# A change to a kernel

A Trainium2 kernel in Tile for eight cores. Each change is traced through the code before it is run; then its result is given, and at the end why.

## The inputs

From the reference program:

~~~python
kernel_name = 'mk_adaln_attn_ffn_d1_seqx_r4_1d57a6'
~~~

The reference program's inputs, by name, type and shape, before any split over the cores:

~~~text
x: bfloat16 [32, 64, 1024]
cond_128: bfloat16 [32, 128]
fside_S_0: bfloat16 [64]
L0_cond_W0: bfloat16 [128, 128]
L0_cond_b0: bfloat16 [128]
L0_cond_W1: bfloat16 [128, 128]
L0_cond_b1: bfloat16 [128]
L0_cond_W2: bfloat16 [128, 8]
L0_cond_b2: bfloat16 [8]
L0_cond_weight: bfloat16 [8, 64, 64, 1]
L0_cond_bias_k: bfloat16 [8, 64]
L0_attn_Wqkv: bfloat16 [1024, 1088]
L0_attn_Wo: bfloat16 [1024, 1024]
L0_cond2_weight: bfloat16 [64, 16, 9]
L0_cond2_c_weight: bfloat16 [64, 128]
L0_ffn_weight: bfloat16 [1024, 1024]
L0_ffn_lora_A: bfloat16 [8, 1024, 16]
L0_ffn_lora_B: bfloat16 [8, 16, 1024]
L0_ffn_gw1: bfloat16 [32, 1024]
L0_ffn_gb1: bfloat16 [32]
L0_ffn_ln_gamma: bfloat16 [32]
L0_ffn_ln_beta: bfloat16 [32]
L0_ffn_gw2: bfloat16 [8, 32]
L0_ffn_gb2: bfloat16 [8]
~~~

## The kernel

This version passes the check below.

~~~python
import math
import ml_dtypes
import numpy as np
import concourse.bass as bass
from concourse import mybir
from concourse.libnrt import get_dma_mask_from_physical, PhysicalAddress, logical_to_physical_core_id
BF = mybir.dt.bfloat16
F32 = mybir.dt.float32
ACT = mybir.ActivationFunctionType
ALU = mybir.AluOpType
AX = mybir.AxisListType
G8 = [list(range(8))]
def input_shard_spec():
    b8 = ("core_a", "core_b", "hbm")
    return {
        "x": (b8, None, None),
        "cond_128": (b8, None),
        "L0_ffn_weight": (b8, None),
        "L0_ffn_lora_A": (b8, None, None),
    }
def _mask(src, dst):
    return get_dma_mask_from_physical(src, dst)
def _tables():
    f = np.float32
    bf = lambda a: np.asarray(a, f).astype(ml_dtypes.bfloat16)
    eye = np.eye(128, dtype=f)
    NEG = f(-1e30)
    q = np.arange(64)
    k = np.arange(64)
    c = [f(bf(2.0 ** (-(r + 1) / 4.0))) for r in range(4)]
    lbs = np.zeros((128, 2, 128), f)
    rbs = np.zeros((128, 512), f)
    lbt = np.zeros((128, 128), f)
    rbt = np.zeros((128, 2, 512), f)
    for half in range(2):
        o = 64 * half
        for rr in range(2):
            r = 2 * rr + half
            for t2 in range(2):
                for qq in range(63):
                    lbs[o + qq, rr, t2 * 64 + qq] = 1.0
                lbs[o + 63, rr, t2 * 64:(t2 + 1) * 64] = c[r] * 2.0 ** (-t2)
            for t in range(8):
                for kk in range(1, 64):
                    rbt[o + kk, rr, t * 64:(t + 1) * 64] = np.where(kk > q, NEG, 0)
                rbt[o, rr, t * 64:(t + 1) * 64] = c[r] * 2.0 ** (-t)
        for b2 in range(2):
            for tp in range(4):
                col = (b2 * 4 + tp) * 64
                for qq in range(63):
                    rbs[o + qq, col:col + 64] = np.where(k > qq, NEG, 0)
                rbs[o + 63, col:col + 64] = 2.0 ** (-2 * tp) * k
            for kk in range(1, 64):
                lbt[o + kk, b2 * 64 + kk] = 1.0
            lbt[o, b2 * 64:(b2 + 1) * 64] = k
    parts = [-eye, lbs.reshape(128, -1), lbt, rbs, rbt.reshape(128, -1)]
    return bf(np.concatenate(parts, axis=1)), eye
def kernel(tc, ins, outs):
    nc = tc.nc
    out = outs[0]
    tab_np, eye_np = _tables()
    tab_d = nc.inline_tensor(tab_np, name="tab")
    em_np = np.zeros((128, 2, 8), np.float32)
    for i in range(128):
        em_np[i, :, i // 16] = 1.0 / 16.0
    em_d = nc.inline_tensor(em_np.reshape(128, 16), name="emask")
    gm_np = (np.arange(128)[:, None] // 16 == np.arange(4)[None, :]).astype(np.float32)
    e32, e64 = np.eye(32, dtype=np.float32), np.eye(64, dtype=np.float32)
    cen_np = np.tile(e32 - np.float32(1.0 / 32.0), (4, 1))
    id_d = nc.inline_tensor(np.concatenate([cen_np, eye_np, gm_np, np.tile(e32, (4, 1))], axis=1).astype(ml_dtypes.bfloat16), name="eyeb")
    NT = tab_np.shape[1]
    import contextlib
    with contextlib.ExitStack() as st:
        cp = st.enter_context(tc.sbuf_pool(name="cp", bufs=1))
        ps = st.enter_context(tc.psum_pool(name="ps", bufs=8))
        def bank(name="bk"):
            return ps.tile([128, 512], F32, name=name, tag="bk")
        x_sb = cp.tile([128, 2, 1024], BF, name="x_sb")
        emb = cp.tile([4, 128], BF, name="emb")
        w0 = cp.tile([128, 128], BF, name="w0")
        w1 = cp.tile([128, 128], BF, name="w1")
        w2 = cp.tile([128, 8], BF, name="w2")
        bcol = cp.tile([128, 2], BF, name="bcol")
        b2row = cp.tile([128, 8], BF, name="b2row")
        cwt = cp.tile([128, 8, 64], BF, name="cwt")
        biask = cp.tile([128, 2, 64], BF, name="biask")
        idt = cp.tile([128, 196], BF, name="idt")
        tab = cp.tile([128, NT], BF, name="tab")
        emask = cp.tile([128, 16], F32, name="emask")
        wqkv = cp.tile([128, 8, 1088], BF, name="wqkv")
        wo = cp.tile([128, 8, 1024], BF, name="wo")
        wn = cp.tile([128, 1024], BF, name="wn")
        lan = cp.tile([128, 8, 16], BF, name="lan")
        gw1 = cp.tile([32, 1024], BF, name="gw1")
        gsm = cp.tile([128, 64], BF, name="gsm")
        gcolb = cp.tile([128, 4], BF, name="gcolb")
        gw2 = cp.tile([128, 128], BF, name="gw2")
        gb2r = cp.tile([33, 8], BF, name="gb2r")
        lorab = cp.tile([128, 1024], BF, name="lorab")
        wx = cp.tile([128, 2, 4, 16, 9], BF, name="wx")
        wsm = cp.tile([64, 16, 9], BF, name="wsm")
        cwn = cp.tile([128, 128], BF, name="cwn")
        ident = idt[:, 32:160]
        centre = idt[0:32, 0:32]
        fold32 = idt[:, 164:196]
        nident = tab[:, 0:128]
        lbs = tab[:, 128:384].rearrange("p (r m) -> p r m", r=2)
        lbt = tab[:, 384:512]
        rbs = tab[:, 512:1024]
        rbt = tab[:, 1024:2048].rearrange("p (r m) -> p r m", r=2)
        warm = cp.tile([128, 512], BF, name="warm")
        nc.vector.memset(b2row[:], 0.0)
        nc.vector.memset(biask[:], 0.0)
        nc.vector.memset(warm[:], 0.0)
        nc.vector.memset(gw2[:], 0.0)
        nc.vector.memset(gcolb[:], 0.0)
        nc.vector.memset(cwn[64:128, :], 0.0)
        nc.vector.memset(wx[64:128], 0.0)
        nc.scalar.dma_start(out=idt[:], in_=id_d[:, :])
        nc.scalar.dma_start(out=w0[:], in_=ins["L0_cond_W0"][:, :])
        nc.scalar.dma_start(out=w1[:], in_=ins["L0_cond_W1"][:, :])
        cw_src = ins["L0_cond_weight"].rearrange("k o i one -> o k (i one)")
        nc.scalar.dma_start(out=wsm[:], in_=ins["L0_cond2_weight"][:, :, :])
        nc.scalar.dma_start(out=gw1[:], in_=ins["L0_ffn_gw1"][:, :])
        nc.scalar.dma_start(out=cwn[0:64, :], in_=ins["L0_cond2_c_weight"][:, :])
        xs = ins["x"].rearrange("(p b) c h -> p (b c) h", b=2)
        for p in range(2):
            nc.sync.dma_start(out=x_sb[:, p, :], in_=xs[p])
        nc.gpsimd.dma_start(out=emb[:], in_=ins["cond_128"][:, :])
        nc.gpsimd.dma_start(out=bcol[:, 0:1], in_=ins["L0_cond_b0"][:].unsqueeze(1))
        nc.gpsimd.dma_start(out=bcol[:, 1:2], in_=ins["L0_cond_b1"][:].unsqueeze(1))
        nc.gpsimd.dma_start(out=w2[:], in_=ins["L0_cond_W2"][:, :])
        nc.gpsimd.dma_start(out=b2row[0:1, :], in_=ins["L0_cond_b2"][:].unsqueeze(0))
        nc.gpsimd.dma_start(out=cwt[0:64], in_=cw_src)
        nc.gpsimd.dma_start(out=cwt[64:128], in_=cw_src)
        nc.gpsimd.dma_start(out=biask[0:8], in_=ins["L0_cond_bias_k"][:, :].unsqueeze(1).to_broadcast([8, 2, 64]))
        nc.gpsimd.dma_start(out=gw2[0:8, 0:32], in_=ins["L0_ffn_gw2"][:, :])
        wq_src = ins["L0_attn_Wqkv"].rearrange("(t p) n -> t p n", p=128)
        for t in range(8):
            nc.sync.dma_start(out=wqkv[:, t, :], in_=wq_src[t])
        nc.sync.dma_start(out=tab[:], in_=tab_d[:, :])
        nc.sync.dma_start(out=wn[:], in_=ins["L0_ffn_weight"][:, :])
        la_src = ins["L0_ffn_lora_A"].rearrange("e (jt j s) r -> j (e jt) s r", jt=2, s=4)
        for jt in range(2):
            nc.sync.dma_start(out=lan[:, 4 * jt:4 * jt + 4, :], in_=la_src[:, jt])
        nc.sync.dma_start(out=gsm[:], in_=ins["fside_S_0"][:].unsqueeze(0).to_broadcast([128, 64]))
        nc.sync.dma_start(out=gcolb[0:32, 0:1], in_=ins["L0_ffn_gb1"][:].unsqueeze(1))
        nc.sync.dma_start(out=gcolb[0:32, 1:2], in_=ins["L0_ffn_ln_gamma"][:].unsqueeze(1))
        nc.sync.dma_start(out=gcolb[0:32, 2:3], in_=ins["L0_ffn_ln_beta"][:].unsqueeze(1))
        nc.sync.dma_start(out=gb2r[32:33, :], in_=ins["L0_ffn_gb2"][:].unsqueeze(0))
        wo_src = ins["L0_attn_Wo"].rearrange("(t p) n -> p t n", p=128)
        for t in range(0, 8, 2):
            nc.sync.dma_start(out=wo[:, t:t + 2, :], in_=wo_src[:, t:t + 2, :])
        nc.sync.dma_start(out=lorab[:], in_=ins["L0_ffn_lora_B"].rearrange("e r o -> (e r) o"))
        nc.sync.dma_start(out=emask[:], in_=em_d[:, :])
        ones = cp.tile([128, 128], BF, name="ones")
        nc.vector.memset(ones[:], 1.0)
        j32 = cp.tile([128, 128], BF, name="j32")
        nc.vector.memset(j32[:], 0.0)
        nc.vector.memset(j32[0:32, 0:32], 1.0 / 32.0)
        epsc = cp.tile([32, 1], F32, name="epsc")
        nc.vector.memset(epsc[:], 1e-5)
        bd = [cp.tile([128, 128], BF, name=f"bd{p}") for p in range(2)]
        for p in range(2):
            nc.vector.memset(bd[p][:], 0.0)
        cw = cp.tile([128, 12, 4, 32], BF, name="cw")
        nc.vector.memset(cw[:], 0.0)
        x1p = [cp.tile([128, 4, 258], BF, name=f"x1p{p}") for p in range(2)]
        for p in range(2):
            nc.vector.memset(x1p[p][:, :, 0:1], 0.0)
            nc.vector.memset(x1p[p][:, :, 257:258], 0.0)
        pwm = bank()
        for _ in range(8):
            nc.tensor.matmul(pwm[:], lhsT=warm[:, 0:128], rhs=warm[:], start=True, stop=True)
        cbias = cp.tile([128, 256], F32, name="cbias")
        cbh = cp.tile([128, 64], BF, name="cbh")
        wxv = wx[:].rearrange("p b g i k -> p (b g i) k")
        ctx_w = cp.tile([128, 64], BF, name="ctx_w")
        gw1T = cp.tile([128, 352], BF, name="gw1T")
        nc.vector.memset(gw1T[:, 256:352], 0.0)
        gcol = cp.tile([128, 16], F32, name="gcol")
        nc.vector.memset(gcol[:], 0.0)
        ctS = cp.tile([128, 9, 32], BF, name="ctS")
        rctx = cp.tile([128, 4, 64], BF, name="rctx")
        def conv_operands():
            pcw = bank()
            nc.tensor.matmul(pcw[:, 288:352], lhsT=cwn[:], rhs=ident[:, 0:64], start=True, stop=True)
            for k in range(9):
                nc.tensor.matmul(pcw[:, 32 * k:32 * k + 32], lhsT=wxv[:, :, k], rhs=fold32, start=True, stop=True)
            nc.scalar.copy(out=ctS[:], in_=pcw[:, 0:288].rearrange("p (k o) -> p k o", o=32))
            nc.scalar.copy(out=ctx_w[:], in_=pcw[:, 288:352])
        def gate_operands():
            pg = bank()
            gv = gw1[:].rearrange("n (jt j s) -> n jt s j", jt=2, s=4)
            for kt in range(8):
                nc.tensor.matmul(pg[:, kt * 32:(kt + 1) * 32], lhsT=gv[:, kt // 4, kt % 4, :], rhs=centre, start=True, stop=True)
            return pg
        def operands_pool():
            for s in range(4):
                nc.gpsimd.tensor_copy(out=cw[:, s:s + 9, s, :], in_=ctS[:])
            nc.gpsimd.tensor_tensor(out=rctx[:], in0=ctx_w[:].unsqueeze(1).to_broadcast([128, 4, 64]),
                                    in1=embT[:].unsqueeze(2).to_broadcast([128, 4, 64]), op=ALU.mult)
        def operands_late():
            pbc = bank()
            nc.tensor.matmul(pbc[:, 0:256], lhsT=ones[:], rhs=rctx[:].rearrange("p b o -> p (b o)"), start=True, stop=True)
            nc.tensor.matmul(pbc[:, 256:257], lhsT=idt[:, 0:128], rhs=gcolb[:, 0:1], start=True, stop=True)
            nc.tensor.matmul(pbc[:, 264:272], lhsT=gw2[:], rhs=ident[:, 0:8], start=True, stop=True)
            nc.vector.tensor_tensor(out=cbias[:].rearrange("p (b o) -> p b o", b=4), in0=pbc[:, 0:256].rearrange("p (b o) -> p b o", b=4),
                                    in1=gsm[:].unsqueeze(1).to_broadcast([128, 4, 64]), op=ALU.add)
            nc.vector.tensor_scalar(out=cbh[:], in0=cbias[:, 192:256], scalar1=1.0 / 32.0, scalar2=None, op0=ALU.mult)
            nc.vector.tensor_copy(out=gcol[0:32, 0:1], in_=pbc[0:32, 256:257])
            nc.vector.tensor_copy(out=gcol[0:32, 8:16], in_=pbc[0:32, 264:272])
        xT = cp.tile([128, 2, 8, 128], BF, name="xT")
        ssum = cp.tile([128, 1088], BF, name="ssum")
        sA = cp.tile([128, 1088], BF, name="sA")
        embT = cp.tile([128, 4], BF, name="embT")
        bcolf = cp.tile([128, 2], F32, name="bcolf")
        h0 = cp.tile([128, 4], BF, name="h0")
        h1 = cp.tile([128, 4, 64], BF, name="h1")
        att = cp.tile([128, 2, 8], F32, name="att")
        amax = cp.tile([128, 2], F32, name="amax")
        asum = cp.tile([128, 2], F32, name="asum")
        pr = cp.tile([128, 2, 8, 64], F32, name="pr")
        aggT = cp.tile([128, 2, 128], BF, name="aggT")
        aggbB = cp.tile([128, 256], BF, name="aggbB")
        aggbc = cp.tile([128, 2], BF, name="aggbc")
        btmp = cp.tile([128, 2, 8], F32, name="btmp")
        xw = cp.tile([128, 2, 8, 128], BF, name="xw")
        xwk = cp.tile([128, 2, 4, 32], BF, name="xwk")
        xwv = cp.tile([128, 2, 32], BF, name="xwv")
        sk4 = cp.tile([128, 4, 32], BF, name="sk4")
        qT = cp.tile([128, 8, 256], BF, name="qT")
        kT = cp.tile([128, 256], BF, name="kT")
        v = cp.tile([128, 2, 32], BF, name="v")
        wtr = cp.tile([128, 8, 144], BF, name="wtr")
        hc = [cp.tile([128, 128], F32, name=f"hc{p}") for p in range(2)]
        call = cp.tile([128, 16], BF, name="call")
        XW = []
        def xtrans(p, q):
            px = bank()
            for u in range(4):
                t = 4 * q + u
                nc.tensor.matmul(px[:, 128 * u:128 * u + 128], lhsT=x_sb[:, p, t * 128:(t + 1) * 128], rhs=ident, start=True, stop=True)
            dst, src = xT[:, p, 4 * q:4 * q + 4, :], px[:].rearrange("p (u n) -> p u n", u=4)
            if p:
                nc.scalar.copy(out=dst, in_=src)
            else:
                nc.vector.tensor_copy(out=dst, in_=src)
        def xwmm(t, p, h):
            nc.tensor.matmul(XW[p][h][:], lhsT=xT[:, p, t, :], rhs=wqkv[:, t, 512 * h:512 * h + 512], start=(t == 0), stop=(t == 7))
        def xwt(t):
            for p in range(2):
                for h in range(2):
                    xwmm(t, p, h)
        def evac_xw(h, p):
            dst = xw[:, p, 4 * h:4 * h + 4, :]
            src = XW[p][h][:].rearrange("p (m n) -> p m n", m=4)
            if p:
                nc.vector.tensor_copy(out=dst, in_=src)
            else:
                nc.scalar.copy(out=dst, in_=src)
        def colsum(out, a, t, eng):
            with nc.allow_low_precision("bf16 column sums"):
                eng.tensor_tensor(out=out[:], in0=a, in1=wqkv[:, t, :], op=ALU.add)
        def mix_products(p):
            if p:
                for k in range(8):
                    nc.scalar.activation(out=pr[:, 1, k, :], in_=cwt[:, k, :], func=ACT.Copy, scale=att[:, 1, k:k + 1])
            else:
                nc.vector.tensor_tensor(out=pr[:, 0], in0=cwt[:], in1=att[:, 0, :].unsqueeze(2).to_broadcast([128, 8, 64]), op=ALU.mult)
        def mix_sums(p):
            nc.vector.tensor_tensor(out=pr[:, p, 0:4], in0=pr[:, p, 0:4], in1=pr[:, p, 4:8], op=ALU.add)
            nc.vector.tensor_tensor(out=pr[:, p, 0:2], in0=pr[:, p, 0:2], in1=pr[:, p, 2:4], op=ALU.add)
            for b in range(2):
                sl = slice(64 * b, 64 * b + 64)
                nc.vector.tensor_tensor(out=bd[p][sl, sl], in0=pr[sl, p, 0, :], in1=pr[sl, p, 1, :], op=ALU.add)
        ET = mybir.EngineType
        with tc.manual_schedule(engines={ET.Activation, ET.PE, ET.DVE, ET.Pool}):
            for p in range(2):
                nc.vector.memset(hc[p][:], 0.0)
                nc.vector.memset(hc[p][32:33, :], 1.0)
            nc.vector.memset(call[:], 0.0)
            nc.scalar.preload_act_table_set("gelu_and_others")
            xtrans(0, 0)
            xtrans(1, 0)
            pt = bank()
            nc.tensor.matmul(pt[:, 0:4], lhsT=emb[:], rhs=ident[0:4, 0:4], start=True, stop=True)
            nc.vector.tensor_copy(out=embT[:], in_=pt[:, 0:4])
            xtrans(0, 1)
            xtrans(1, 1)
            nc.scalar.copy(out=bcolf[:], in_=bcol[:])
            nc.tensor.matmul(pt[:, 8:12], lhsT=w0[:], rhs=embT[:], start=True, stop=True)
            nc.scalar.activation(out=h0[:], in_=pt[:, 8:12], func=ACT.Gelu, bias=bcolf[:, 0:1])
            for b in range(2):
                nc.vector.tensor_tensor(
                    out=wx[0:64, b].rearrange("p g i k -> p g (i k)"), in0=wsm[:].rearrange("p i k -> p (i k)").unsqueeze(1).to_broadcast([64, 4, 144]),
                    in1=idt[0:64, 160:164].unsqueeze(2).to_broadcast([64, 4, 144]), op=ALU.mult)
            XW.extend([[bank() for h in range(2)] for p in range(2)])
            xwt(0)
            pg = gate_operands()
            nc.tensor.matmul(pt[:, 16:20], lhsT=w1[:], rhs=h0[:], start=True, stop=True)
            nc.scalar.activation(out=h1[:], in_=pt[:, 16:20].unsqueeze(2).to_broadcast([128, 4, 64]), func=ACT.Gelu, bias=bcolf[:, 1:2])
            nc.scalar.preload_act_table_set("natural_log_exp_and_others")
            xwt(1)
            pl = bank()
            for p in range(2):
                lh = h1[:, 2 * p:2 * p + 2, :].rearrange("p a o -> p (a o)")
                nc.tensor.matmul(pl[:, 8 * p:8 * p + 8], lhsT=ones[:], rhs=b2row[:], start=True, stop=False)
                nc.tensor.matmul(pl[:, 8 * p:8 * p + 8], lhsT=lh, rhs=w2[:], start=False, stop=True)
            plv = pl[:, 0:16].rearrange("p (a k) -> p a k", a=2)
            nc.vector.tensor_reduce(out=amax[:], in_=plv, axis=AX.X, op=ALU.max)
            nc.vector.tensor_tensor(out=att[:], in0=plv, in1=amax[:].unsqueeze(2).to_broadcast([128, 2, 8]), op=ALU.subtract)
            nc.scalar.activation(out=att[:], in_=att[:], func=ACT.Exp)
            nc.scalar.copy(out=gw1T[:, 0:256], in_=pg[:, 0:256])
            nc.vector.tensor_reduce(out=asum[:], in_=att[:], axis=AX.X, op=ALU.add)
            nc.vector.reciprocal(out=asum[:], in_=asum[:])
            nc.vector.tensor_tensor(out=att[:], in0=att[:], in1=asum[:].unsqueeze(2).to_broadcast([128, 2, 8]), op=ALU.mult)
            conv_operands()
            for t in range(1, 4):
                colsum(sA, wqkv[:, 0, :] if t == 1 else sA[:], t, nc.gpsimd)
            operands_pool()
            xwt(2)
            mix_products(1)
            mix_products(0)
            mix_sums(0)
            xwt(3)
            nc.tensor.matmul(pl[:, 16:24], lhsT=biask[:].rearrange("p b o -> p (b o)"), rhs=ident[:, 0:8], start=True, stop=True)
            nc.vector.tensor_tensor(out=btmp[:], in0=att[:], in1=pl[:, 16:24].unsqueeze(1).to_broadcast([128, 2, 8]), op=ALU.mult)
            with nc.allow_low_precision("bf16 bias"):
                nc.vector.tensor_reduce(out=aggbc[:], in_=btmp[:], axis=AX.X, op=ALU.add)
            xwt(4)
            colsum(ssum, wqkv[:, 4, :], 5, nc.vector)
            mix_sums(1)
            xwt(5)
            xwt(6)
            colsum(ssum, ssum[:], 6, nc.vector)
            pa = bank()
            for p in range(2):
                nc.tensor.matmul(pa[:, 128 * p:128 * p + 128], lhsT=bd[p][:], rhs=ident, start=True, stop=True)
            for p in range(2):
                nc.tensor.matmul(pa[:, 256 + 128 * p:256 + 128 * p + 128], lhsT=aggbc[:, p:p + 1].to_broadcast([128, 128]), rhs=ident, start=True, stop=True)
            nc.scalar.copy(out=aggT[:], in_=pa[:, 0:256].rearrange("p (a n) -> p a n", a=2))
            nc.scalar.copy(out=aggbB[:], in_=pa[:, 256:512])
            colsum(ssum, ssum[:], 7, nc.vector)
            for p in range(2):
                xwmm(7, p, 0)
                evac_xw(0, p)
            with nc.allow_low_precision("bf16 column sums"):
                nc.vector.tensor_tensor(out=ssum[:], in0=ssum[:], in1=sA[:], op=ALU.add)
            nc.gpsimd.tensor_copy(out=sk4[:], in_=ssum[:, 1024:1056].unsqueeze(1).to_broadcast([128, 4, 32]))
            nc.gpsimd.tensor_copy(out=wtr[:, :, 128:144], in_=lan[:])
            nc.gpsimd.tensor_copy(out=gcol[0:32, 1:3], in_=gcolb[0:32, 1:3])
            nc.gpsimd.tensor_copy(out=gcol[32:33, 8:16], in_=gb2r[32:33, :])
            XKV = bank()
            for p in range(2):
                for t in range(8):
                    nc.tensor.matmul(XKV[:, 64 * p:64 * p + 64], lhsT=xT[:, p, t, :], rhs=wqkv[:, t, 1024:1088], start=(t == 0), stop=(t == 7))
            xkv = XKV[:, 0:128].rearrange("p (a n) -> p a n", a=2)
            nc.scalar.copy(out=xwk[:], in_=xkv[:, :, 0:32].unsqueeze(2).to_broadcast([128, 2, 4, 32]))
            nc.scalar.copy(out=xwv[:], in_=xkv[:, :, 32:64])
            for p in range(2):
                xwmm(7, p, 1)
                evac_xw(1, p)
            Q = {}
            def mix_q(m2):
                Q[m2] = bank()
                for u in range(2):
                    m = 2 * m2 + u
                    for p in range(2):
                        nc.tensor.matmul(Q[m2][:, 256 * u + 128 * p:256 * u + 128 * p + 128], lhsT=xw[:, p, m, :], rhs=aggT[:, p, :], start=(u == 0 and p == 0), stop=False, skip_group_check=True)
            def bias_q(m2):
                for u in range(2):
                    m = 2 * m2 + u
                    nc.tensor.matmul(Q[m2][:, 256 * u:256 * u + 256], lhsT=ssum[:, m * 128:(m + 1) * 128], rhs=aggbB[:], start=False, stop=True, skip_group_check=True)
                dst = qT[:, 2 * m2:2 * m2 + 2, :]
                src = Q[m2][:].rearrange("p (u n) -> p u n", u=2)
                if m2 % 2:
                    nc.scalar.copy(out=dst, in_=src)
                else:
                    nc.vector.tensor_copy(out=dst, in_=src)
            mix_q(0)
            mix_q(1)
            bias_q(0)
            bias_q(1)
            pk = bank()
            for p in range(2):
                nc.tensor.matmul(pk[:, 128 * p:128 * p + 128], lhsT=xwk[:, p].rearrange("p a d -> p (a d)"), rhs=aggT[:, p, :], start=(p == 0), stop=False, skip_group_check=True)
            nc.tensor.matmul(pk[:, 0:256], lhsT=sk4[:].rearrange("p a d -> p (a d)"), rhs=aggbB[:], start=False, stop=True, skip_group_check=True)
            for p in range(2):
                o = pk[:, 256 + p * 32:256 + (p + 1) * 32]
                nc.tensor.matmul(o, lhsT=aggT[:, p, :], rhs=xwv[:, p, :], start=True, stop=False)
                nc.tensor.matmul(o, lhsT=aggbB[:, 128 * p:128 * p + 128], rhs=ssum[:, 1056:1088], start=False, stop=True)
            nc.scalar.activation(out=kT[:], in_=pk[:, 0:256], func=ACT.Copy, scale=1.0 / math.sqrt(32.0))
            nc.vector.tensor_copy(out=v[:], in_=pk[:, 256:320].rearrange("p (a d) -> p a d", a=2))
            for m2 in range(2, 4):
                mix_q(m2)
                bias_q(m2)
        mx = [cp.tile([128, 4, 8], BF, name=f"mx{p}") for p in range(2)]
        PT = [[cp.tile([128, 512], BF, name=f"PT{p}{r}") for r in range(4)] for p in range(2)]
        atT = cp.tile([128, 8, 4, 64], BF, name="atT")
        Tb = [None, None]
        Sb = [None, None]
        def score_bias(p, r):
            if r == 0:
                Sb[p] = [bank() for _ in range(4)]
            hs = slice(64 * (r % 2), 64 * (r % 2) + 64)
            nc.tensor.matmul(Sb[p][r][:], lhsT=lbs[hs, r // 2, :], rhs=rbs[hs, :], start=True, stop=False, skip_group_check=True)
        def scores(p, rset):
            for b2 in range(2):
                b = 2 * p + b2
                for tp in range(4):
                    for t2 in range(2):
                        for r in rset:
                            rs = slice(32 * r, 32 * r + 32)
                            c0 = (b2 * 4 + tp) * 64
                            nc.tensor.matmul(
                                Sb[p][r][64 * t2:64 * t2 + 64, c0:c0 + 64],
                                lhsT=qT[rs, 2 * tp + t2, b * 64:(b + 1) * 64],
                                rhs=kT[rs, b * 64:(b + 1) * 64], start=False, stop=True, skip_group_check=True,
                                tile_position=(32 * r, 64 * t2))
            for r in rset:
                nc.vector.tensor_reduce(out=mx[p][:, r, :], in_=Sb[p][r][:].rearrange("q (g k) -> q g k", k=64), axis=AX.X, op=ALU.max)
        def scoresT(p, rset):
            if 0 in rset:
                Tb[p] = [bank() for _ in range(4)]
            for r in rset:
                hs = slice(64 * (r % 2), 64 * (r % 2) + 64)
                nc.tensor.matmul(Tb[p][r][:], lhsT=lbt[hs, :], rhs=rbt[hs, r // 2, :], start=True, stop=False, skip_group_check=True)
            for b2 in range(2):
                b = 2 * p + b2
                for r in rset:
                    rs = slice(32 * r, 32 * r + 32)
                    nc.tensor.matmul(
                        Tb[p][r][64 * b2:64 * b2 + 64, :], lhsT=kT[rs, b * 64:(b + 1) * 64],
                        rhs=qT[rs, :, b * 64:(b + 1) * 64], start=False, stop=False, skip_group_check=True,
                        tile_position=(32 * r, 64 * b2))
        def probs(p, r):
            for tp in range(4):
                for b2 in range(2):
                    g = b2 * 4 + tp
                    lh = mx[p][:, r, g:g + 1].to_broadcast([128, 64])
                    nc.tensor.matmul(Tb[p][r][64 * b2:64 * b2 + 64, tp * 128:(tp + 1) * 128], lhsT=lh, rhs=nident, start=False, stop=True, skip_group_check=True, tile_position=(0, 64 * b2))
            nc.scalar.activation(out=PT[p][r][:], in_=Tb[p][r][:], func=ACT.Exp)
        DO = {}
        def pv(p, is_v, rset):
            if (p, is_v) not in DO:
                DO[p, is_v] = [bank() for b2 in range(2)]
            dst = DO[p, is_v]
            for r in rset:
                for b2 in range(2):
                    hs = slice(64 * b2, 64 * b2 + 64)
                    os_ = slice(32 * r, 32 * r + 32)
                    lh = v[hs, p, :] if is_v else ones[hs, 0:32]
                    nc.tensor.matmul(dst[b2][os_, :], lhsT=lh, rhs=PT[p][r][hs, :], start=True, stop=True, tile_position=(64 * b2, 32 * r))
        def normalise(p):
            D, O = DO[p, False], DO[p, True]
            ld = [cp.tile([128, 512], F32, name=f"ld{p}{b2}") for b2 in range(2)]
            rc = [cp.tile([128, 512], F32, name=f"rc{p}{b2}") for b2 in range(2)]
            for b2 in range(2):
                nc.scalar.activation(out=ld[b2][:], in_=D[b2][:], func=ACT.Ln)
                nc.scalar.activation(out=rc[b2][:], in_=ld[b2][:], func=ACT.Exp, scale=-1.0)
            for b2 in range(2):
                nc.vector.tensor_tensor(
                    out=atT[:, :, 2 * p + b2, :], in0=O[b2][:].rearrange("p (t q) -> p t q", q=64),
                    in1=rc[b2][:].rearrange("p (t q) -> p t q", q=64), op=ALU.mult)
        x2T = cp.tile([128, 8, 4, 64], BF, name="x2T")
        x2f = x2T[:].rearrange("p k b o -> p k (b o)")
        pw = {}
        def outproj(p, h, lo, hi):
            if lo == 0:
                pw[p, h] = bank()
            for t in range(lo, hi):
                nc.tensor.matmul(pw[p, h][:], lhsT=atT[:, t, 2 * p:2 * p + 2, :], rhs=wo[:, t, 512 * h:512 * h + 512], start=(t == 0), stop=(t == 7))
            if hi == 8:
                nc.vector.tensor_tensor(
                    out=x1p[p][:, :, 1 + 128 * h:129 + 128 * h].rearrange("p s j -> p j s"),
                    in0=pw[p, h][:].rearrange("p (j s) -> p j s", s=4),
                    in1=x_sb[:, p, 512 * h:512 * h + 512].rearrange("p (j s) -> p j s", s=4), op=ALU.add)
        C = {}
        def conv(p, jt):
            C[p] = [bank() for _ in range(4)]
            by_act = (2, 3) if p else ()
            for pi in range(12):
                l = pi - 4
                sh, dj = l % 4, l // 4
                for blk in range(4):
                    bs = slice(32 * blk, 32 * blk + 32)
                    a = 1 + dj + 128 * jt
                    nc.tensor.matmul(
                        C[p][blk][:, jt * 128:(jt + 1) * 128], lhsT=x1p[p][bs, sh, a:a + 128],
                        rhs=cw[bs, pi, :, :], start=(pi == 0), stop=(pi == 11 and blk not in by_act), tile_position=(32 * blk, 0))
            for blk in by_act:
                bs = slice(32 * blk, 32 * blk + 32)
                h = blk % 2
                nc.tensor.matmul(
                    C[p][blk][:, jt * 128:(jt + 1) * 128], lhsT=ones[bs, :],
                    rhs=cbh[bs, 32 * h:32 * h + 32].unsqueeze(1).to_broadcast([32, 4, 32]), start=False, stop=True, tile_position=(32 * blk, 0))
            for blk in range(4):
                b, h = 2 * p + blk // 2, blk % 2
                dst = x2T[:, 4 * jt:4 * jt + 4, b, 32 * h:32 * h + 32]
                src = C[p][blk][:, 128 * jt:128 * jt + 128].rearrange("p (k o) -> p k o", o=32)
                if blk in by_act:
                    nc.scalar.copy(out=dst, in_=src)
                else:
                    nc.vector.tensor_tensor(out=dst, in0=src, in1=cbias[:, b * 64 + 32 * h:b * 64 + 32 * h + 32].unsqueeze(1).to_broadcast([128, 4, 32]), op=ALU.add)
        m8 = cp.tile([128, 2, 8], F32, name="m8")
        oh = cp.tile([128, 2, 2, 8], BF, name="oh")
        G = [None, None]
        V = [None, None]
        sqs = [None, None]
        def gate_h(p, lo, hi):
            if lo == 0:
                G[p] = bank()
            for kt in range(lo, hi):
                nc.tensor.matmul(G[p][:, 0:128], lhsT=gw1T[:, 32 * kt:32 * kt + 128], rhs=x2f[:, kt, 128 * p:128 * p + 128], start=(kt == 0), stop=(kt == 7))
        def gate_var(p):
            sq = cp.tile([128, 128], BF, name=f"sq{p}")
            nc.scalar.activation(out=sq[:], in_=G[p][:, 0:128], func=ACT.Square, bias=gcol[:, 0:1])
            nc.vector.tensor_scalar(out=hc[p][0:32, :], in0=G[p][0:32, 0:128], scalar1=gcol[0:32, 0:1], scalar2=gcol[0:32, 1:2], op0=ALU.add, op1=ALU.mult)
            sqs[p] = sq
        def gate_norm(p):
            rs = cp.tile([32, 128], F32, name=f"rs{p}")
            V[p] = bank()
            nc.tensor.matmul(V[p][:, 0:128], lhsT=j32[:], rhs=sqs[p][:], start=True, stop=True)
            nc.scalar.activation(out=rs[:], in_=V[p][0:32, 0:128], func=ACT.Ln, bias=epsc[:])
            nc.scalar.activation(out=rs[:], in_=rs[:], func=ACT.Exp, scale=-0.5)
            nc.vector.tensor_tensor(out=hc[p][0:32, :], in0=hc[p][0:32, :], in1=rs[:], op=ALU.mult)
            nc.vector.tensor_scalar(out=hc[p][0:32, :], in0=hc[p][0:32, :], scalar1=gcol[0:32, 2:3], scalar2=0.0, op0=ALU.add, op1=ALU.max)
        def gate_top(p):
            nc.tensor.matmul(V[p][:, 128:136], lhsT=hc[p][:], rhs=gcol[:, 8:16], start=True, stop=True)
            nc.vector.max(out=m8[:, p, :], in_=V[p][:, 128:136])
            nc.vector.tensor_tensor(out=oh[:, p], in0=V[p][:, 128:136].unsqueeze(1).to_broadcast([128, 2, 8]),
                                    in1=m8[:, p, 0:2].unsqueeze(2).to_broadcast([128, 2, 8]), op=ALU.is_equal)
        ge = cp.tile([128, 2], F32, name="ge")
        g12 = cp.tile([128, 2, 2], F32, name="g12")
        wtok = cp.tile([128, 2, 2, 8, 16], BF, name="wtok")
        tk = cp.tile([128, 2, 2, 128], F32, name="tk")
        tmpT = cp.tile([128, 256], F32, name="tmpT")
        L = [None, None]
        def lora_down(p, lo, hi):
            if lo == 0:
                L[p] = bank()
            ts = slice(128 * p, 128 * p + 128)
            for kt in range(lo, hi):
                nc.tensor.matmul(L[p][:, 0:128], lhsT=wA[:, kt].rearrange("p e r -> p (e r)"), rhs=x2f[:, kt, ts], start=(kt == 0), stop=(kt == 7))
            if hi == 8:
                nc.scalar.copy(out=tmpT[:, ts], in_=L[p][:, 0:128])
        def token_gates(p):
            nc.vector.tensor_tensor(out=ge[:, p:p + 1], in0=m8[:, p, 1:2], in1=m8[:, p, 0:1], op=ALU.subtract)
            nc.scalar.activation(out=ge[:, p:p + 1], in_=ge[:, p:p + 1], func=ACT.Exp)
            nc.vector.tensor_scalar(out=g12[:, p, 0:1], in0=ge[:, p:p + 1], scalar1=1.0, scalar2=None, op0=ALU.add)
            nc.vector.reciprocal(out=g12[:, p, 0:1], in_=g12[:, p, 0:1])
            nc.vector.tensor_tensor(out=g12[:, p, 1:2], in0=ge[:, p:p + 1], in1=g12[:, p, 0:1], op=ALU.mult)
        def token_weights(p, eng):
            for k in range(2):
                eng.tensor_tensor(out=wtok[:, p, k], in0=oh[:, p, k, :].unsqueeze(2).to_broadcast([128, 8, 16]),
                                  in1=g12[:, p, k:k + 1].unsqueeze(2).to_broadcast([128, 8, 16]), op=ALU.mult)
        def weighted_down(p):
            pwt = bank()
            for k in range(2):
                nc.tensor.matmul(pwt[:, 128 * k:128 * k + 128], lhsT=wtok[:, p, k].rearrange("p e r -> p (e r)"), rhs=ident, start=True, stop=True)
            nc.vector.tensor_tensor(out=tk[:, p], in0=pwt[:, 0:256].rearrange("p (k n) -> p k n", k=2),
                                    in1=tmpT[:, 128 * p:128 * p + 128].unsqueeze(1).to_broadcast([128, 2, 128]), op=ALU.mult)
        F = {}
        def ffn(p, h, lo, hi):
            if lo == 0:
                F[p, h] = bank()
            for kt in range(lo, hi):
                nc.tensor.matmul(F[p, h][:], lhsT=x2f[:, kt, 128 * p:128 * p + 128], rhs=wall[:, 4 * h:4 * h + 4, kt, 0:128], start=(kt == 0), stop=False)
        cnt = cp.tile([1, 16], BF, name="cnt")
        def counts():
            pcn = bank()
            for p in range(2):
                nc.tensor.matmul(pcn[:, 0:16], lhsT=ones[:], rhs=oh[:, p].rearrange("t k e -> t (k e)"), start=(p == 0), stop=(p == 1))
            nc.vector.tensor_copy(out=cnt[:], in_=pcn[0:1, 0:16])
        wall = cp.tile([128, 8, 8, 144], BF, name="wall")
        wnv = wn[:].rearrange("n (jt j s) -> n jt s j", jt=2, s=4)
        with tc.manual_schedule(engines={mybir.EngineType.PE}):
            for r in range(4):
                score_bias(0, r)
            scores(0, range(4))
            scoresT(0, range(4))
            probs(0, 0)
            probs(0, 1)
            score_bias(1, 0)
            score_bias(1, 1)
            probs(0, 2)
            scores(1, (0, 1))
            probs(0, 3)
            score_bias(1, 2)
            score_bias(1, 3)
            scores(1, (2, 3))
            pv(0, False, range(4))
            pv(0, True, range(4))
            normalise(0)
            scoresT(1, (0, 1))
            probs(1, 0)
            probs(1, 1)
            scoresT(1, (2, 3))
            probs(1, 2)
            probs(1, 3)
            for jt in range(2):
                ptr = bank()
                for s in range(4):
                    nc.tensor.matmul(ptr[:, s * 128:(s + 1) * 128], lhsT=wnv[:, jt, s, :], rhs=ident, start=True, stop=True)
                nc.vector.tensor_copy(out=wtr[:, 4 * jt:4 * jt + 4, 0:128], in_=ptr[:].rearrange("p (s n) -> p s n", s=4))
        with tc.collective(replica_groups=G8, shared_outs=[wall[:]], sems=1) as cc:
            inc = cc.remote_dma_broadcast_einops(wall[:], wtr[:], remote_sem=cc.sems[0], repeat="R p k n -> S p R k n")
            cc.wait_inc(cc.sems[0], inc, acquire=[wall[:]])
        wA = cp.tile([128, 8, 8, 16], BF, name="wA")
        nc.gpsimd.tensor_copy(out=wA[:].rearrange("p k e r -> p e k r"), in_=wall[:, :, :, 128:144])
        with tc.manual_schedule(engines={mybir.EngineType.PE}):
            outproj(0, 0, 0, 5)
            pv(1, False, range(4))
            pv(1, True, range(4))
            normalise(1)
            outproj(0, 0, 5, 8)
            outproj(0, 1, 0, 8)
            operands_late()
            outproj(1, 0, 0, 8)
            conv(0, 0)
            conv(0, 1)
            outproj(1, 1, 0, 8)
            gate_h(0, 0, 8)
            gate_var(0)
            conv(1, 0)
            conv(1, 1)
            gate_norm(0)
            gate_h(1, 0, 4)
            lora_down(0, 0, 4)
            gate_h(1, 4, 8)
            gate_var(1)
            lora_down(0, 4, 8)
            gate_norm(1)
            gate_top(0)
            ffn(0, 0, 0, 5)
            gate_top(1)
            token_gates(0)
            token_weights(0, nc.gpsimd)
            ffn(0, 0, 5, 7)
            counts()
            ffn(0, 0, 7, 8)
            weighted_down(0)
            token_gates(1)
            ffn(0, 1, 0, 2)
        with tc.collective(replica_groups=G8, shared_outs=[call[0:8, :]], sems=1) as cc:
            inc = cc.remote_dma_broadcast_einops(call[0:8, :], cnt[:], remote_sem=cc.sems[0], repeat="R p n -> S (R p) n")
            cc.wait_inc(cc.sems[0], inc, acquire=[call[0:8, :]])
        alw = cp.tile([128, 16], F32, name="alw")
        al = cp.tile([128, 2], F32, name="al")
        tw = cp.tile([128, 2, 128], BF, name="tw")
        ob = cp.tile([128, 2, 1024], BF, name="ob")
        def finish(p, h):
            nc.tensor.matmul(F[p, h][:], lhsT=tw[:, p, :], rhs=lorab[:, 512 * h:512 * h + 512], start=False, stop=True)
            n = 256 if h == 0 else 512
            for lo in range(512 * h, 512 * h + 512, n):
                nc.vector.tensor_tensor(
                    out=ob[:, p, lo:lo + n].rearrange("p (j s) -> p j s", s=4),
                    in0=F[p, h][:, lo - 512 * h:lo - 512 * h + n].rearrange("p (j s) -> p j s", s=4),
                    in1=x1p[p][:, :, 1 + lo // 4:1 + (lo + n) // 4].rearrange("p s j -> p j s"), op=ALU.add)
        with tc.manual_schedule(engines={mybir.EngineType.PE, mybir.EngineType.DVE}):
            pca = bank()
            nc.tensor.matmul(pca[:, 0:16], lhsT=ones[:], rhs=call[:], start=True, stop=True)
            nc.vector.scalar_tensor_tensor(out=alw[:], in0=pca[:, 0:16], scalar=768.0, in1=emask[:], op0=ALU.is_le, op1=ALU.mult)
            nc.vector.tensor_reduce(out=al[:], in_=alw[:].rearrange("p (k e) -> p k e", k=2), axis=AX.X, op=ALU.add)
            ffn(0, 1, 2, 6)
            def allow(p):
                nc.vector.tensor_scalar(out=tk[:, p, 0, :], in0=tk[:, p, 0, :], scalar1=al[:, 0:1], scalar2=None, op0=ALU.mult)
                nc.vector.scalar_tensor_tensor(out=tw[:, p, :], in0=tk[:, p, 1, :], scalar=al[:, 1:2], in1=tk[:, p, 0, :], op0=ALU.mult, op1=ALU.add)
            allow(0)
            token_weights(1, nc.vector)
            finish(0, 0)
            ffn(0, 1, 6, 8)
            finish(0, 1)
            lora_down(1, 0, 8)
            weighted_down(1)
            allow(1)
            ffn(1, 0, 0, 8)
            finish(1, 0)
            ffn(1, 1, 0, 8)
            finish(1, 1)
        rec = cp.tile([128, 7, 2, 1024], BF, name="rec")
        chunks = [(0, 0, 64, 0, 256), (0, 64, 128, 0, 256), (0, 0, 128, 256, 512), (0, 0, 128, 512, 768),
                  (0, 0, 128, 768, 1024), (1, 0, 128, 0, 256), (1, 0, 128, 256, 512), (1, 0, 128, 512, 1024)]
        ov = out.rearrange("(R a b) c n -> a (b c) R n", R=8, a=2)
        with tc.collective(replica_groups=G8, shared_outs=[rec[:]], sems=len(chunks)) as cc:
            for arm in tc.SwitchCoreId([mybir.EngineType.Pool, mybir.EngineType.SP], n=256):
                rank = arm.logical % 8
                root = arm.logical - rank
                me = logical_to_physical_core_id(arm.logical, arm.node_id_4 & 1, trn_type="TRN2")
                if rank:
                    pd = logical_to_physical_core_id(root, arm.node_id_4 & 1, trn_type="TRN2")
                    pa = PhysicalAddress.from_phys(pd)
                    for i, (p, a, z, lo, hi) in enumerate(chunks):
                        hs = slice(lo, hi)
                        cc.remote_dma(rec[a:z, rank - 1, p, hs], ob[a:z, p, hs], remote_sem=cc.sems[i],
                                      pid=pa.pnc, routing_id=pa.rid, dma_engine_mask=_mask(me, pd))
                else:
                    cc.wait_entry_barrier(synchronizes=[])
                    phys = [logical_to_physical_core_id(root + r, arm.node_id_4 & 1, trn_type="TRN2") for r in range(8)]
                    n = sum(bin(_mask(q, me)).count("1") for q in phys[1:])
                    own = {0: [(0, 0), (0, 1)], 5: [(1, 0)], 6: [(1, 1)]}
                    for i, (p, a, z, lo, hi) in enumerate(chunks):
                        hs = slice(lo, hi)
                        for op, h in own.get(i, []):
                            ho = slice(512 * h, 512 * h + 512)
                            nc.sync.dma_start(out=ov[op][:, 0, ho], in_=ob[:, op, ho])
                        cc.wait_inc(cc.sems[i], n, acquire=[rec[a:z, :, p, hs]])
                        nc.sync.dma_start(out=ov[p][a:z, 1:8, hs], in_=rec[a:z, :, p, hs])
~~~

## The check

Each version is built for the chip and then run in the instruction-level simulator with its race detector on. The run must end, and the outputs must be finite and agree with the reference within bounds. A version can fail by a data race, a semaphore race, a deadlock, NaN or inf, wrong values, a read of memory that it has not written, or a refusal by the build. The simulator fills memory that was never written with NaN and refuses most reads of bytes that still belong to an earlier tile. Tile gives a tile its slot at its first write; tiles of one tag take their slots in the order in which the code first writes them, while other ready work may be reordered; a deadlock over slots is found when the kernel is built. The race detector takes semaphore waits and drains, with what follows from them, as order. Queue order serves between TensorE's matmuls and transposes, except in the row-tile case below; on another engine it does not order a compute instruction's write after an earlier compute instruction's read, whatever the distance. It also counts as data races, when nothing orders them, two engines on one PSUM bank and 32-partition quadrant, reads included; two matmuls from different row tiles of one tiling mode into one bank and quadrant; and two Pool instructions in which different Q7 cores both read or both write the same 16 partitions, the cores being counted from each operand's start partition. A wait on an engine's compute instruction covers its earlier compute instructions. Most reads of SBUF or PSUM bytes last written under another tensor's name are refused, padding included.

## Change 1, to the kernel above

~~~diff
--- before.py
+++ after.py
@@ -60,10 +60,6 @@
     out = outs[0]
     tab_np, eye_np = _tables()
     tab_d = nc.inline_tensor(tab_np, name="tab")
-    em_np = np.zeros((128, 2, 8), np.float32)
-    for i in range(128):
-        em_np[i, :, i // 16] = 1.0 / 16.0
-    em_d = nc.inline_tensor(em_np.reshape(128, 16), name="emask")
     gm_np = (np.arange(128)[:, None] // 16 == np.arange(4)[None, :]).astype(np.float32)
     e32, e64 = np.eye(32, dtype=np.float32), np.eye(64, dtype=np.float32)
     cen_np = np.tile(e32 - np.float32(1.0 / 32.0), (4, 1))
@@ -86,7 +82,6 @@
         biask = cp.tile([128, 2, 64], BF, name="biask")
         idt = cp.tile([128, 196], BF, name="idt")
         tab = cp.tile([128, NT], BF, name="tab")
-        emask = cp.tile([128, 16], F32, name="emask")
         wqkv = cp.tile([128, 8, 1088], BF, name="wqkv")
         wo = cp.tile([128, 8, 1024], BF, name="wo")
         wn = cp.tile([128, 1024], BF, name="wn")
@@ -152,7 +147,6 @@
         for t in range(0, 8, 2):
             nc.sync.dma_start(out=wo[:, t:t + 2, :], in_=wo_src[:, t:t + 2, :])
         nc.sync.dma_start(out=lorab[:], in_=ins["L0_ffn_lora_B"].rearrange("e r o -> (e r) o"))
-        nc.sync.dma_start(out=emask[:], in_=em_d[:, :])
         ones = cp.tile([128, 128], BF, name="ones")
         nc.vector.memset(ones[:], 1.0)
         j32 = cp.tile([128, 128], BF, name="j32")
@@ -534,7 +528,7 @@
         ge = cp.tile([128, 2], F32, name="ge")
         g12 = cp.tile([128, 2, 2], F32, name="g12")
         wtok = cp.tile([128, 2, 2, 8, 16], BF, name="wtok")
-        tk = cp.tile([128, 2, 2, 128], F32, name="tk")
+        tk = cp.tile([128, 2, 2, 128], BF, name="tk")
         tmpT = cp.tile([128, 256], F32, name="tmpT")
         L = [None, None]
         def lora_down(p, lo, hi):
@@ -555,10 +549,12 @@
             for k in range(2):
                 eng.tensor_tensor(out=wtok[:, p, k], in0=oh[:, p, k, :].unsqueeze(2).to_broadcast([128, 8, 16]),
                                   in1=g12[:, p, k:k + 1].unsqueeze(2).to_broadcast([128, 8, 16]), op=ALU.mult)
-        def weighted_down(p):
+        def weigh_mm(p):
             pwt = bank()
             for k in range(2):
                 nc.tensor.matmul(pwt[:, 128 * k:128 * k + 128], lhsT=wtok[:, p, k].rearrange("p e r -> p (e r)"), rhs=ident, start=True, stop=True)
+            return pwt
+        def weigh_mul(p, pwt):
             nc.vector.tensor_tensor(out=tk[:, p], in0=pwt[:, 0:256].rearrange("p (k n) -> p k n", k=2),
                                     in1=tmpT[:, 128 * p:128 * p + 128].unsqueeze(1).to_broadcast([128, 2, 128]), op=ALU.mult)
         F = {}
@@ -620,60 +616,62 @@
             outproj(1, 0, 0, 8)
             conv(0, 0)
             conv(0, 1)
-            outproj(1, 1, 0, 8)
+            outproj(1, 1, 0, 4)
             gate_h(0, 0, 8)
             gate_var(0)
+            outproj(1, 1, 4, 8)
+            gate_norm(0)
             conv(1, 0)
             conv(1, 1)
-            gate_norm(0)
+        with tc.manual_schedule(engines={ET.PE, ET.DVE, ET.Activation, ET.Pool}):
             gate_h(1, 0, 4)
-            lora_down(0, 0, 4)
+            gate_top(0)
             gate_h(1, 4, 8)
             gate_var(1)
-            lora_down(0, 4, 8)
-            gate_norm(1)
-            gate_top(0)
-            ffn(0, 0, 0, 5)
-            gate_top(1)
+            lora_down(0, 0, 8)
             token_gates(0)
             token_weights(0, nc.gpsimd)
-            ffn(0, 0, 5, 7)
+            gate_norm(1)
+            ffn(0, 0, 0, 4)
+            pwt0 = weigh_mm(0)
+            gate_top(1)
+            ffn(0, 0, 4, 6)
             counts()
-            ffn(0, 0, 7, 8)
-            weighted_down(0)
+            weigh_mul(0, pwt0)
             token_gates(1)
+            ffn(0, 0, 6, 8)
             ffn(0, 1, 0, 2)
         with tc.collective(replica_groups=G8, shared_outs=[call[0:8, :]], sems=1) as cc:
             inc = cc.remote_dma_broadcast_einops(call[0:8, :], cnt[:], remote_sem=cc.sems[0], repeat="R p n -> S (R p) n")
             cc.wait_inc(cc.sems[0], inc, acquire=[call[0:8, :]])
-        alw = cp.tile([128, 16], F32, name="alw")
         al = cp.tile([128, 2], F32, name="al")
-        tw = cp.tile([128, 2, 128], BF, name="tw")
+        tw = cp.tile([128, 2, 2, 128], BF, name="tw")
         ob = cp.tile([128, 2, 1024], BF, name="ob")
         def finish(p, h):
-            nc.tensor.matmul(F[p, h][:], lhsT=tw[:, p, :], rhs=lorab[:, 512 * h:512 * h + 512], start=False, stop=True)
+            for k in range(2):
+                nc.tensor.matmul(F[p, h][:], lhsT=tw[:, p, k, :], rhs=lorab[:, 512 * h:512 * h + 512], start=False, stop=(k == 1))
             n = 256 if h == 0 else 512
             for lo in range(512 * h, 512 * h + 512, n):
                 nc.vector.tensor_tensor(
                     out=ob[:, p, lo:lo + n].rearrange("p (j s) -> p j s", s=4),
                     in0=F[p, h][:, lo - 512 * h:lo - 512 * h + n].rearrange("p (j s) -> p j s", s=4),
                     in1=x1p[p][:, :, 1 + lo // 4:1 + (lo + n) // 4].rearrange("p s j -> p j s"), op=ALU.add)
-        with tc.manual_schedule(engines={mybir.EngineType.PE, mybir.EngineType.DVE}):
+        with tc.manual_schedule(engines={ET.PE, ET.DVE, ET.Activation}):
             pca = bank()
-            nc.tensor.matmul(pca[:, 0:16], lhsT=ones[:], rhs=call[:], start=True, stop=True)
-            nc.vector.scalar_tensor_tensor(out=alw[:], in0=pca[:, 0:16], scalar=768.0, in1=emask[:], op0=ALU.is_le, op1=ALU.mult)
-            nc.vector.tensor_reduce(out=al[:], in_=alw[:].rearrange("p (k e) -> p k e", k=2), axis=AX.X, op=ALU.add)
+            for k in range(2):
+                nc.tensor.matmul(pca[:, k:k + 1], lhsT=call[:, 8 * k:8 * k + 8].unsqueeze(2).to_broadcast([128, 8, 16]), rhs=ones[:, 0:1], start=True, stop=True)
+            nc.vector.tensor_scalar(out=al[:], in0=pca[:, 0:2], scalar1=768.0, scalar2=1.0 / 16.0, op0=ALU.is_le, op1=ALU.mult)
             ffn(0, 1, 2, 6)
             def allow(p):
-                nc.vector.tensor_scalar(out=tk[:, p, 0, :], in0=tk[:, p, 0, :], scalar1=al[:, 0:1], scalar2=None, op0=ALU.mult)
-                nc.vector.scalar_tensor_tensor(out=tw[:, p, :], in0=tk[:, p, 1, :], scalar=al[:, 1:2], in1=tk[:, p, 0, :], op0=ALU.mult, op1=ALU.add)
+                nc.vector.tensor_scalar(out=tw[:, p, 0, :], in0=tk[:, p, 0, :], scalar1=al[:, 0:1], scalar2=None, op0=ALU.mult)
+                nc.scalar.activation(out=tw[:, p, 1, :], in_=tk[:, p, 1, :], func=ACT.Copy, scale=al[:, 1:2])
             allow(0)
             token_weights(1, nc.vector)
             finish(0, 0)
             ffn(0, 1, 6, 8)
             finish(0, 1)
             lora_down(1, 0, 8)
-            weighted_down(1)
+            weigh_mul(1, weigh_mm(1))
             allow(1)
             ffn(1, 0, 0, 8)
             finish(1, 0)
~~~

### Trace

1. Hunks, in the diff's order.
   - `em_np`, `em_d`, the tile `emask` and its load on the sync queue go.
   - `tk` turns from F32 to BF.
   - `weighted_down` splits into `weigh_mm` (one bank, two matmuls) and `weigh_mul` (DVE).
   - In the third PE block `outproj(1,1)` is cut at t=4, and `gate_norm(0)` moves before `conv(1,0)`.
   - A new block with PE, DVE, Activation and Pool in written order starts at `gate_h(1, 0, 4)`. The gate, lora, ffn and count calls inside are reshuffled.
   - `alw` goes; `tw` becomes [128,2,2,128]; `finish` runs two closing matmuls.
   - The last block adds Activation. `pca` now takes two one-column matmuls, `al` one `tensor_scalar`, and `allow` one DVE and one ScalarE instruction.

2. Removed names. `emask` was read only by the old `scalar_tensor_tensor`, and `alw` only by the old reduce; both readers are gone. Both call sites of `weighted_down` are rewritten. `ET = mybir.EngineType` is set before the first manual block in the same function, so the new blocks find it. The removed DMA takes its only consumer with it. `tk` shrinks by 1024 bytes per partition, `tw` grows by 512, and `emask` and `alw` go, so space falls.

3. Does the new count give the same `al`? The stationary operand is `call[:, 8 * k:8 * k + 8].unsqueeze(2).to_broadcast([128, 8, 16])`. Its column m = 16e + r holds `call[:, 8k+e]`, and the moving operand is `ones[:, 0:1]`. So `pca[m, k]` is the sum over all partitions of `call[:, 8k + m//16]`. For k=0, m=0 that is expert 0; m=63 gives expert 3; for k=1, m=127 it is column 15. The old code took all 16 sums on each partition and kept the column with e = i//16 at weight 1/16. The new one computes (sum <= 768) times 1/16 directly. The results are equal, and the row order (e r) matches `lorab` and `wtok`.

4. Is anything in that read unwritten? `nc.vector.memset(call[:], 0.0)` covers 128 rows, and the collective writes rows 0 to 7 under the same name with `acquire=[call[0:8, :]]`. `ones` is a full memset. The two matmuls write columns 0 and 1, and the DVE reads exactly `pca[:, 0:2]`. The second `start=True` clears the bank's bits, not its data, as the Trainium skill's PSUM page states, and column 0 is already final.

5. Operand legality in that matmul. Both operands are BF in SBUF. The output is [128,1] F32 at 4-byte offsets. A three-dimensional stationary operand already occurs in `lhsT=atT[:, t, 2 * p:2 * p + 2, :]`, though there the two free dims merge, while [8 step 1][16 step 0] does not merge. Step 0 occurs in `mx[...].to_broadcast([128, 64])`. The Trainium skill describes an operand as a start plus step/count pairs, which can express both steps. Whether weight loading narrows the form is not shown by any printed line; this stays a small residue.

6. `tensor_scalar` with `op0=ALU.is_le, op1=ALU.mult`: one PSUM input, two immediates, F32 output in SBUF. One PSUM tensor input is within the VectorE rule.

7. `allow`. For k=0 the DVE writes `tw[:, p, 0, :]` from `tk[:, p, 0, :]`. For k=1 ScalarE writes `tw[:, p, 1, :]` with `scale=al[:, 1:2]`, an F32 [128,1] pointer, the form `mix_products` uses. The two outputs are disjoint. `al` is written by DVE and read by ScalarE, a tracked cross-engine dependency. Copy is in every table set by the Trainium skill's ScalarE page, so the active table cannot break it.

8. `finish`. F starts with `start=(kt == 0), stop=False`, eight kt matmuls accumulate, then k=0 adds with stop False and k=1 with stop True. The sum of the two products equals the old single product with `tw = tk0*al0 + tk1*al1`. Rounding: `tk` in BF is one rounding per term, while multiplying by 0 or 1/16 is exact; the former `tw` was rounded to BF once as well. No meaningful loss follows.

9. Split `outproj(1,1)`. t=0..3 opens `pw[1,1]` with start at t=0; `gate_h(0, 0, 8)` then uses another bank; t=4..7 closes, and `hi == 8` evacuates into `x1p[1]` columns 129 to 256. `conv(1,0)` reads up to column 2+127 = 129, and it comes after. Two open groups in different banks do not clear each other.

10. Live banks in tag "bk" (8 slots), in written order.
   - `pw11` 1, `G0` 2; `gate_var(0)` drops it to 1; `outproj(1,1,4,8)` to 0.
   - `gate_norm(0)` opens V0: 1. `conv(1,0)` takes four: 5, then back to 1. `conv(1,1)` does the same.
   - `gate_h(1,0,4)`: 2. `gate_top(0)` ends V0: 1. `gate_var(1)`: 0.
   - L0: 1, then 0. V1: 1. F00: 2. `pwt0`: 3. `gate_top(1)` ends V1: 2. `pcn`: 3, then 2. `weigh_mul` ends `pwt0`: 1. F01: 2.
   - Last block: `pca` 3, then 2; `finish(0,0)` 1; `finish(0,1)` 0.
   The maximum is 5, so each new bank can be reached by finishing only earlier-written instructions.

11. Can four fixed engine orders deadlock in the new block? Each instruction must depend only on earlier-written ones. `gate_top(0)` needs hc[0] and V0 from `gate_norm(0)`. `token_gates(0)` needs `m8[:, 0]`. `token_weights(0)` needs `oh[:, 0]` and `g12`. `weigh_mm(0)` needs `wtok` from Pool, written above it. `weigh_mul(0, pwt0)` needs `tmpT` columns 0..127 from `lora_down(0, 0, 8)`, above it. `gate_top(1)` follows `gate_norm(1)`. `counts()` reads `oh` of both p and comes after both. `token_gates(1)` follows `gate_top(1)`. Every edge points backwards, so no cycle is possible.

12. V[0] now stays open across `conv(1,*)`, whose matmuls are row tiles. Could they share a bank with V0? V0 is live until `gate_top(0)` reads it, so its slot cannot be handed out; conv takes four others. A bank taken over from conv is released only after its DVE or ScalarE reader, which follows the row-tile writes.

13. Pool neighbours: the two `token_weights` instructions start at partition 0 on every operand and span 128 partitions, so the same core serves the same partitions. They write different k halves of `wtok`. `wA` is written earlier, under its own name, before `lora_down` reads it.

14. Last block order. ScalarE runs `allow(0)`, the `lora_down(1)` copy, then `allow(1)`. DVE runs `al`, `allow(0)`, `token_weights(1)`, the `finish(0,*)` adds, `weigh_mul(1)`, `allow(1)`, the `finish(1,*)` adds. `weigh_mul(1, weigh_mm(1))` follows both `token_weights(1, nc.vector)` and the `tmpT` copy. The dependencies again point backwards.

15. Weighing. No fault was found. The riskiest new access is the broadcast stationary operand over `call`. Its bytes are closed by the full memset and the acquire of rows 0 to 7, its values by step 3; only the builder's view of the unmerged pattern stays unproved. Forecast: it passes.

Verdict before the run: it passes the check (chance of passing: 86 in 100).

### Result

The version was refused by the build.

~~~text
AssertionError: matmul: the stationary operand (lhsT) lowers to [[16, 128], [1, 8], [0, 16]], which must be a [K, M] pattern with exactly one free dimension (got 3 dims including the partition dim); slice or rearrange lhsT so its free dims merge (the compiler back end: "RHS AP can only have one free dimension")
~~~

## Trying a fix

Step 5 named this operand's unmerged free dims but left them a residue. Message `[1, 8], [0, 16]` is its expert step and zero-step repeat; lhsT allows one free dimension. Repair must store the 128 columns as `wtok` does. Other printed stationary operands merge or have one free dimension.

~~~diff
--- before.py
+++ after.py
@@ -645,4 +645,5 @@
             inc = cc.remote_dma_broadcast_einops(call[0:8, :], cnt[:], remote_sem=cc.sems[0], repeat="R p n -> S (R p) n")
             cc.wait_inc(cc.sems[0], inc, acquire=[call[0:8, :]])
+        callx = cp.tile([128, 2, 8, 16], BF, name="callx")
         al = cp.tile([128, 2], F32, name="al")
         tw = cp.tile([128, 2, 2, 128], BF, name="tw")
@@ -658,7 +659,8 @@
                     in1=x1p[p][:, :, 1 + lo // 4:1 + (lo + n) // 4].rearrange("p s j -> p j s"), op=ALU.add)
         with tc.manual_schedule(engines={ET.PE, ET.DVE, ET.Activation}):
+            nc.vector.tensor_copy(out=callx[:].rearrange("p k e r -> p (k e) r"), in_=call[:].unsqueeze(2).to_broadcast([128, 16, 16]))
             pca = bank()
             for k in range(2):
-                nc.tensor.matmul(pca[:, k:k + 1], lhsT=call[:, 8 * k:8 * k + 8].unsqueeze(2).to_broadcast([128, 8, 16]), rhs=ones[:, 0:1], start=True, stop=True)
+                nc.tensor.matmul(pca[:, k:k + 1], lhsT=callx[:, k].rearrange("p e r -> p (e r)"), rhs=ones[:, 0:1], start=True, stop=True)
             nc.vector.tensor_scalar(out=al[:], in0=pca[:, 0:2], scalar1=768.0, scalar2=1.0 / 16.0, op0=ALU.is_le, op1=ALU.mult)
             ffn(0, 1, 2, 6)
~~~

The copy fills all 256 columns of `callx`, and each lhsT slice merges to 128 unit-step columns. It reads `call` under the acquire, so it waits for the counts, and copying BF to BF changes no value. `callx` costs 512 bytes per partition, which the smaller `tk` and removed `emask` and `alw` more than cover. The copy depends only on earlier code. The main risk is a fault in the reordered blocks that the build refusal hid. Chance of passing: 87 in 100.

The patched version passed the check.

The run confirms that the materialised `callx` is a legal stationary operand; it was not run on a chip. The patch cures the fault and keeps both one-column matmuls. It gives up 512 bytes per partition and puts a DVE copy before them. "Repair must store the 128 columns" is too strong: the first kernel's `lhsT=ones[:], rhs=call[:]` meets the rule without storing them.

## Why change 1 failed

The deciding rule comes from the build's message: a matmul's stationary operand is a [K, M] pattern with exactly one free dimension. Two free dims merge only if the outer step equals the inner step times the inner count; here 16 times 0 is 0, and the outer step is 1. Before the change `lhsT=ones[:], rhs=call[:]` kept a plain tile stationary, and the selection by expert was done on the DVE.

On a chip. The build refuses this version, so no program exists and nothing reaches a chip.

The trace in hindsight. Step 5 went wrong. It noted that "[8 step 1][16 step 0] does not merge", then closed on the general remark that an operand is a start plus step/count pairs, and step 15 let that "small residue" pass. The remark covers operands in general and was assumed to cover the stationary one. Both precedents it named have one free dim: `atT[:, t, 2 * p:2 * p + 2, :]` merges to 128 elements, and `mx[p][:, r, g:g + 1].to_broadcast([128, 64])` is one step-0 dim.

The printed kernel pointed the other way. It flattens stationary operands explicitly, as in `wtok[:, p, k].rearrange("p e r -> p (e r)")` and `xwk[:, p].rearrange("p a d -> p (a d)")`, while an unmerged pattern such as `wall[:, 4 * h:4 * h + 4, kt, 0:128]` stands as `rhs`.

The value argument of step 3 carries over to the patched version, where `callx` holds the same columns in the same (e r) order. Its run passed with the reordered blocks, the split `tw` and the ScalarE half of `allow` in place.

To carry over. When a change puts a broadcast or sliced view into `lhsT` of a matmul, write out its step/count pairs and check that the free dims merge into one. A pattern that is accepted as `rhs` is no evidence for `lhsT`.
